# A change to a kernel

A Trainium2 kernel in raw Bass. Each change is traced through the code before it is run; then its result is given, and at the end why.

## The inputs

From the reference program:

~~~python
kernel_name = 'mk_seq_preln_d1_jaxref_r4_ef20d3'
_drawn_inputs = setup_inputs
def setup_inputs(seed: int=0):
    np.random.seed(seed)
    _w = jnp.asarray
    def _L0_attn_setup():
        import jax, jax.numpy as jnp
        import numpy as np
        B, L, DM, ED, N, R, K = (2, 256, 256, 512, 16, 64, 4)
        key = jax.random.key(seed)
        ks = jax.random.split(key, 8)
        s = 0.02
        x = jax.random.normal(ks[0], (B, L, DM), jnp.float32)
        in_proj_w = jax.random.normal(ks[1], (2 * ED, DM), jnp.float32) * s
        conv_w = jax.random.normal(ks[2], (ED, 1, K), jnp.float32) * 0.3
        x_proj_w = jax.random.normal(ks[3], (R + 2 * N, ED), jnp.float32) * s
        dt_proj_w = jax.random.normal(ks[4], (ED, R), jnp.float32) * R ** (-0.5)
        dt_proj_b = jax.random.uniform(ks[5], (ED,), jnp.float32, minval=-4.6, maxval=-2.3)
        A_log = jnp.log(jnp.tile(jnp.arange(1, N + 1, dtype=jnp.float32), (ED, 1)))
        D = jnp.ones((ED,), jnp.float32)
        out_proj_w = jax.random.normal(ks[6], (DM, ED), jnp.float32) * s
        return dict(x=x, in_proj_w=in_proj_w, conv_w=conv_w, x_proj_w=x_proj_w, dt_proj_w=dt_proj_w, dt_proj_b=dt_proj_b, A_log=A_log, D=D, out_proj_w=out_proj_w)
    _L0_attn_in = _L0_attn_setup()
    def _L0_ffn_setup():
        import jax, jax.numpy as jnp
        import numpy as np
        D_MODEL = 256
        EXPERT_DIM = 128
        N_EXPERTS = 8
        TOP_K = 2
        def _sq_relu(h):
            return jnp.square(jax.nn.relu(h))
        key = jax.random.key(seed)
        ks = jax.random.split(key, 6)
        s = 0.02
        x = jax.random.normal(ks[0], (2, 512, D_MODEL), dtype=jnp.float32)
        Ws1 = jax.random.normal(ks[1], (D_MODEL, EXPERT_DIM), dtype=jnp.float32) * s
        Ws2 = jax.random.normal(ks[2], (EXPERT_DIM, D_MODEL), dtype=jnp.float32) * s
        W1 = jax.random.normal(ks[3], (N_EXPERTS, D_MODEL, EXPERT_DIM), dtype=jnp.float32) * s
        W2 = jax.random.normal(ks[4], (N_EXPERTS, EXPERT_DIM, D_MODEL), dtype=jnp.float32) * s
        Wr = jax.random.normal(ks[5], (D_MODEL, N_EXPERTS), dtype=jnp.float32) * s
        return {'x': x, 'Ws1': Ws1, 'Ws2': Ws2, 'W1': W1, 'W2': W2, 'Wr': Wr}
    _L0_ffn_in = _L0_ffn_setup()
    _d = {'L0_attn_x': _L0_attn_in['x'], 'L0_attn_in_proj_w': _L0_attn_in['in_proj_w'], 'L0_attn_conv_w': _L0_attn_in['conv_w'], 'L0_attn_x_proj_w': _L0_attn_in['x_proj_w'], 'L0_attn_dt_proj_w': _L0_attn_in['dt_proj_w'], 'L0_attn_dt_proj_b': _L0_attn_in['dt_proj_b'], 'L0_attn_A_log': _L0_attn_in['A_log'], 'L0_attn_D': _L0_attn_in['D'], 'L0_attn_out_proj_w': _L0_attn_in['out_proj_w'], 'L0_ffn_Ws1': _L0_ffn_in['Ws1'], 'L0_ffn_Ws2': _L0_ffn_in['Ws2'], 'L0_ffn_W1': _L0_ffn_in['W1'], 'L0_ffn_W2': _L0_ffn_in['W2'], 'L0_ffn_Wr': _L0_ffn_in['Wr']}
    _x0 = _d['L0_attn_x']
    _d['L0_attn_x'] = jax.random.normal(jax.random.fold_in(jax.random.key(seed), 1), (8, 1024, 256), dtype=_x0.dtype)
    del _x0
    return _d
def setup_inputs(seed=0):
    import zlib
    import numpy as np
    out = dict(_drawn_inputs(seed))
    spreads = {'L0_attn_D': (1.0, 0.2)}
    factors = {}
    for name, (base, spread) in spreads.items():
        noise = np.random.default_rng([zlib.crc32(name.encode()), seed]).standard_normal(out[name].shape)
        drawn = base * np.exp(spread * noise) if base else spread * noise
        out[name] = jnp.asarray(drawn.astype(out[name].dtype))
    for name, factor in factors.items():
        out[name] = (out[name] * factor).astype(out[name].dtype)
    return out
~~~

## The kernel

This version passes the check below. Parts that the changes do not touch are left out, as marked.

~~~python
from contextlib import ExitStack
import concourse.bass as bass
from concourse import mybir
F32 = mybir.dt.float32
I32 = mybir.dt.int32
ALU = mybir.AluOpType
ACT = mybir.ActivationFunctionType
P = 128
CH = 512
EPS = 1e-5
EXPS = "natural_log_exp_and_others"
BANK_A = {0: [("z", 0, 3)], 2: [("o", -2, 1)], 4: [("yt", -1, 3)], 7: [("z", 1, 0)], 10: [("ut", 0, 2)], 11: [("res", -1, 1)],
# ... lines 13 to 30 left out
def mamba_moe(nc, x, in_wT, conv_w, x_wT, dt_wT, dt_b, A_log, D, out_wT, Ws1, Ws2, W1, W2, Wr, out):
    NB, L, DM = x.shape
    ED = out_wT.shape[0]
    N = A_log.shape[1]
    K = conv_w.shape[2]
    R = dt_wT.shape[0]
    F = Ws1.shape[1]
    NE = Wr.shape[1]
    G = ED // P
    KD = DM // P
    TB = CH // P
    HV = L // CH
    NQ = NB * HV
    FX = R + 2 * N
    Q = 2
    RT = 4
    KT = P // RT
    J = CH // P
    NP = N // Q
    S = G * NP
    NR = N // RT
    QC = G * NR
    DR, HR, XR, BR, UR, LD = 6, 5, 6, 8, 2, 3
# ... lines 54 to 62 left out
    with ExitStack() as ctx:
# ... lines 64 to 67 left out
        def sem(name):
            return ctx.enter_context(nc.semaphore(name))
# ... lines 70 to 76 left out
        w_out = sb("w_out", [P, G, DM])
        w_hr = sb("w_hr", [P, KD, F + NE])
        w_s2 = sb("w_s2", [P, DM])
        ident = sb("ident", [P, P])
        mask = sb("mask", [P, KT])
        mhalf = sb("mhalf", [P, 2 * TB])
        minus = sb("minus", [P, 2 * TB])
# ... lines 84 to 86 left out
        xt = sb("xt", [P, TB, DM])
# ... lines 88 to 91 left out
        xnT = [sb(f"xnT{i}", [P, KD, CH]) for i in range(2)]
        xp = sb("xp", [P, G, K - 1 + CH])
        xc = sb("xc", [P, XR, CH])
        gate = [sb(f"gate{i}", [P, TB, ED]) for i in range(2)]
# ... lines 96 to 101 left out
        cb = sb("cb", [P, N, CH])
        da = sb("da", [P, DR, Q, CH])
        hs = sb("hs", [P, HR, Q, CH])
        hlast = sb("hlast", [P, G, N])
        first = sb("first", [P, G, N])
        ygT = sb("ygT", [P, G, CH])
        x1 = sb("x1", [P, TB, DM])
        st2 = sb("st2", [P, TB, 6])
        mv2, ve2, rstd2, neg2, shift2 = (mv_b[:, TB:2 * TB, :], ve_b[:, TB:2 * TB], rstd_b[:, TB:2 * TB],
                                         neg_b[:, TB:2 * TB], shift_b[:, TB:2 * TB])
        x2n = sb("x2n", [P, TB, DM])
# ... lines 113 to 118 stand in the diff
        is_top = sb("is_top", [P, NQ, TB, NE])
        den = sb("den", [P, NQ, TB])
        prob = sb("prob", [P, NQ, TB, NE])
        any_c = sb("any_c", [P, 2])
        any_p = sb("any_p", [P, 1])
        flag = sb("flag", [1, 1], I32)
        BX = pb("BX", RT * CH)
        Y = [pb("Y0"), pb("Y1")]
        PA, PB = pb("PA"), pb("PB")
        def x_in(c):
            return x2n if c == 1 else x1 if c == 2 else xt
        def bank_of(stage, c, i):
            if (stage, c, i) == ("dt", 0, 1):
                return BX[:, CH:2 * CH], 0, s_d1, s_d1_out
            if (stage, c, i) in a_use:
                return PA, a_use[stage, c, i], s_pa, s_pa_out
            return PB, b_use[stage, c, i], s_pb, s_pb_out
# ... lines 136 to 138 left out
        def released(stage, c, i):
            _, n, _, out = bank_of(stage, c, i)
            return out, n + 1
        BOTH = (1, NQ - 4)
        def shifted2(c):
            return (s_sh, c + 5) if c + 1 <= BOTH[1] else (s_sh2, c + 1 - BOTH[1])
        def conv_bank(v):
            return Y[1] if v == G + 1 else Y[(v + 1) % 2]
        s_win, s_wt, s_x, s_xr = sem("s_win"), sem("s_wt"), sem("s_x"), sem("s_xr")
        s_x1, s_x2 = sem("s_x1"), sem("s_x2")
        s_cst, s_cb, s_x2o, s_out = sem("s_cst"), sem("s_cb"), sem("s_x2o"), sem("s_out")
        s_const, s_ident, s_aneg, s_mask, s_wdt = (sem("s_const"), sem("s_ident"), sem("s_aneg"), sem("s_mask"),
                                                   sem("s_wdt"))
        s_x0, s_sc0, s_tap0, s_xc0 = sem("s_x0"), sem("s_sc0"), sem("s_tap0"), sem("s_xc0")
        s_z0, s_z0_out = sem("s_z0"), sem("s_z0_out")
        s_xn0, s_wc, s_d1, s_d1_out = sem("s_xn0"), sem("s_wc"), sem("s_d1"), sem("s_d1_out")
        s_da, s_bx, s_scan, s_hl, s_y0, s_hc, s_y, s_gm = (sem("s_da"), sem("s_bx"), sem("s_scan"), sem("s_hl"),
                                                           sem("s_y0"), sem("s_hc"), sem("s_y"), sem("s_gm"))
        s_dec, s_cr = sem("s_dec"), sem("s_cr")
        s_pa, s_pa_out, s_pb, s_pb_out = sem("s_pa"), sem("s_pa_out"), sem("s_pb"), sem("s_pb_out")
        s_st, s_mv, s_ve, s_rs, s_neg, s_sh, s_xn = (sem("s_st"), sem("s_mv"), sem("s_ve"), sem("s_rs"),
                                                     sem("s_neg"), sem("s_sh"), sem("s_xn"))
        s_yx, s_yx_out, s_zero, s_bdd = sem("s_yx"), sem("s_yx_out"), sem("s_zero"), sem("s_bdd")
        s_halo, s_xp, s_tap, s_xc, s_gate, s_abs, s_ex, s_ln, s_u, s_xcd, s_bd = (
            sem("s_halo"), sem("s_xp"), sem("s_tap"), sem("s_xc"), sem("s_gate"), sem("s_abs"), sem("s_ex"), sem("s_ln"), sem("s_u"),
            sem("s_xcd"), sem("s_bd"))
        s_st2, s_mv2, s_ve2, s_rs2, s_neg2, s_sh2, s_xn2 = (
            sem("s_st2"), sem("s_mv2"), sem("s_ve2"), sem("s_rs2"), sem("s_neg2"), sem("s_sh2"),
            sem("s_xn2"))
        s_max, s_ist, s_gap, s_ge, s_den, s_prob, s_relu, s_h = (
            sem("s_max"), sem("s_ist"), sem("s_gap"), sem("s_ge"), sem("s_den"), sem("s_prob"), sem("s_relu"),
            sem("s_h"))
        e_sp, e_sp_out, e_yt, e_yt_out, e_o, e_res, e_xn = (sem("e_sp"), sem("e_sp_out"), sem("e_yt"), sem("e_yt_out"),
                                                            sem("e_o"), sem("e_res"), sem("e_xn"))
# ... lines 173 to 178 stand in the diff
            sem("r_out"))
        r_mv = sem("r_mv")
        def pe_bx(e, m):
            c, i = divmod(m, QC)
            g, p = divmod(i, NR)
            e.wait_ge(s_scan, RT * m)
# ... lines 185 to 191 left out
            for j in range(J):
                for q in range(RT):
                    rows = slice(q * KT, (q + 1) * KT)
                    mm = e.matmul(BX[:, q * CH + j * P:q * CH + (j + 1) * P], uT[rows, g, j, :],
# ... lines 196 to 198 left out
        def pe_skip(e, c, g):
            m = G * c + g
            e.wait_ge(s_gm, max(0, m - 1))
# ... lines 202 to 206 left out
            for t in range(TB):
                mm = e.matmul(Y[m % 2][:, t * P:(t + 1) * P], xc[:, m % XR, t * P:(t + 1) * P], ident[:, :],
                              is_transpose=True, start=(t == 0), stop=False, skip_group_check=True)
            mm.then_inc(s_y0, 1)
        def pe_sum(e, k):
            c, i = divmod(k, S)
            g, p = divmod(i, NP)
            e.wait_ge(s_hc, k + 1)
            for q in range(Q):
                for t in range(TB):
                    mm = e.matmul(Y[(G * c + g) % 2][:, t * P:(t + 1) * P], hs[:, k % HR, q, t * P:(t + 1) * P],
                                  ident[:, :], is_transpose=True, start=False,
                                  stop=(p == NP - 1 and q == Q - 1), skip_group_check=True)
            mm.then_inc(s_y, 1)
# ... lines 221 to 237 left out
        def pe_xp(e, v):
# ... lines 239 to 243 left out
            else:
                e.wait_ge(s_gm, v - G - 2)
            if g == 0:
                for kk in range(KD):
                    e.wait_ge(*released("trc", c, kk))
# ... lines 249 to 252 left out
        def pe_xp_first(e, g):
            for kk in range(KD):
                if g == 0:
                    e.wait_ge(*released("trc", 0, kk))
# ... lines 257 to 259 left out
        def pe_z_first(e, t, parts=range(2)):
# ... lines 261 to 302 left out
        def pe_yt(e, c, g):
            bank, n, done, out = bank_of("yt", c, g)
            e.wait_ge(out, n)
            e.wait_ge(s_gm, G * c + g + 1)
# ... lines 307 to 309 left out
        def pe_out(e, c, t, lo=0, hi=G):
            kk, t2 = divmod(t, 2)
            bank, n, done, out = bank_of("res", c, kk)
            if t2 == 0 and lo == 0:
                e.wait_ge(out, n)
                for g in range(2, G):
                    e.wait_ge(*released("yt", c, g))
# ... lines 317 to 321 left out
        def pe_otr(e, c, kk):
# ... lines 323 to 325 left out
            for t in range(TB):
                mm = e.transpose(bank[:, t * P:(t + 1) * P], x2n[:, t, kk * P:(kk + 1) * P], ident[:, :])
            mm.then_inc(done, 1)
        def pe_hidden(e, c, kk):
            bank, n, done, out = bank_of("hl", c, kk)
            e.wait_ge(out, n)
            e.wait_ge(*released("otr", c, 1))
            for t2 in range(2):
                t = 2 * kk + t2
                for k2 in range(KD):
                    mm = e.matmul(bank[:, t2 * (F + NE):(t2 + 1) * (F + NE)], x2T[:, k2, t * P:(t + 1) * P], w_hr[:, k2, :],
                                  start=(k2 == 0), stop=(k2 == KD - 1))
            mm.then_inc(done, 1)
        def pe_htr(e, c):
            e.wait_ge(s_pb_out, b_use["ht", c, 0])
            e.wait_ge(s_relu, 2 * (c + 1))
            for t in range(TB):
                mm = e.transpose(PB[:, t * P:(t + 1) * P], h_tok[:, t, :], ident[:, :])
            mm.then_inc(s_pb, 1)
        def pe_shared(e, c, kk):
            bank, n, done, out = bank_of("o", c, kk)
            e.wait_ge(out, n)
            e.wait_ge(s_pb_out, b_use["ht", c, 0] + 1)
            for t2 in range(2):
                t = 2 * kk + t2
                mm = e.matmul(bank[:, t2 * DM:(t2 + 1) * DM], hT[:, t * P:(t + 1) * P], w_s2[:, :], start=True,
# ... lines 352 to 374 stand in the diff
            for _ in range(n):
                e.matmul(Y[(m + 1) % 2][:, 0:P], ident[:, :], ident[:, :], start=True, stop=True)
        def tensor(e):
            e.wait_ge(s_ident, 1)
            for _ in range(24):
                e.matmul(Y[1][:, 0:P], ident[:, :], ident[:, :], start=True, stop=True)
            pe_trc_first(e)
            for _ in range(3):
                e.matmul(Y[1][:, 0:P], ident[:, :], ident[:, :], start=True, stop=True)
# ... lines 384 to 404 left out
            for c in range(NQ):
                for s in range(S):
# ... lines 407 to 473 left out
                    if k >= 2:
                        pe_sum(e, k - 2)
# ... lines 476 to 483 left out
                    if s == 30 and c == NQ - 1:
                        pe_yt(e, c, 2)
                    if c == 0 and s in (25, 27):
                        e.wait_ge(*released("bt", 1, 0))
                        for _ in range(5):
# ... lines 489 to 529 stand in the diff
                    for kk in range(KD):
                        mm = e.matmul(BX[:, lo:lo + F + NE], x2T[:, kk, t * P:(t + 1) * P], w_hr[:, kk, :],
                                      start=(kk == 0), stop=(kk == KD - 1))
                mm.then_inc(e_hl, 1)
            for h in range(2):
# ... lines 535 to 548 stand in the diff
            e.matmul(Y[0][0:1, 0:1], any_p[:, :], ones[:, :], start=True, stop=True).then_inc(s_any, 1)
        def act_exp(e, k, parts=range(2)):
            c, i = divmod(k, S)
            g, p = divmod(i, NP)
            e.wait_ge(s_scan, max(0, Q * (k - DR + 1)))
            h = c % HV
            if p == 0:
                _, n, _, out = bank_of("dt", c, g)
                e.wait_ge(out, n + 1)
                if h:
                    e.wait_ge(s_cr, S * (c // HV))
                    e.activation(first[:, g, :], a_neg[:, g, :], ACT.Exp, scale=delta[:, g, 0:1]).then_inc(s_dec, 1)
            for q in parts:
                n = Q * p + q
                e.activation(da[:, k % DR, q, h:], delta[:, g, h:], ACT.Exp,
                             scale=a_neg[:, g, n:n + 1]).then_inc(s_da, 1)
        def act_norm(e, c):
            e.wait_ge(s_sh, c + 1)
            for t in range(TB):
                ins = e.activation(x_in(c)[:, t, :], x_in(c)[:, t, :], ACT.Identity, bias=shift[:, t:t + 1], scale=rstd[:, t:t + 1])
            ins.then_inc(s_xn, 1)
# ... lines 570 to 588 left out
        def act_xp(e, v):
# ... lines 590 to 595 left out
            e.activation(bank[:, :], bank[:, :], ACT.Copy, scale=w_conv[:, g, K - 1:K]).then_inc(s_tap, 1)
        def act_xp_first(e, g):
# ... lines 598 to 602 left out
            e.activation(bank, bank, ACT.Copy, scale=w_conv[:, g, K - 1:K]).then_inc(s_sc0, 1)
# ... lines 604 to 606 left out
        def act_z_first(e, t):
            e.wait_ge(s_z0, {2: 4, 3: 3}.get(t, t + 1))
            e.activation(gate[0][:, t, :], Y[t % 2][:, :], ACT.Copy).then_inc(s_z0_out, 1)
        def act_z(e, c, t):
            bank, n, done, out = bank_of("z", c, t)
            e.wait_ge(done, n + 1)
            if t == 0 and c >= 2:
                for g in range(2, G):
                    e.wait_ge(*written("yt", c - 2, g))
            e.activation(gate[c % 2][:, t, :], bank[:, :], ACT.Copy).then_inc(out, 1)
# ... lines 617 to 622 left out
        def act_silu_z(e, c):
            if c == 0:
                e.wait_ge(s_z0_out, TB)
            else:
                for t in range(TB):
                    e.wait_ge(*released("z", c, t))
            e.activation(gate[c % 2][:, :, :], gate[c % 2][:, :, :], ACT.Silu).then_inc(s_gate, 1)
# ... lines 630 to 674 left out
        def act_norm2(e, c):
# ... lines 676 to 681 left out
            for t in range(TB):
                ins = e.activation(x2n[:, t, :], x1[:, t, :], ACT.Identity, bias=shift2[:, t:t + 1],
                                   scale=rstd2[:, t:t + 1])
# ... lines 685 to 707 left out
        def scalar(e):
# ... lines 709 to 711 left out
            for t in range(TB):
                e.activation(xt[:, t, :], xt[:, t, :], ACT.Identity, bias=shift[:, t:t + 1],
                             scale=rstd[:, t:t + 1]).then_inc(s_xn0 if t < TB - 1 else s_xn, 1)
# ... lines 715 to 747 left out
            for c in range(NQ):
                for s in range(S):
# ... lines 750 to 808 left out
                    if 0 <= k + DR - 1 < S * NQ:
# ... lines 810 to 826 left out
                        act_dbc(e, c + 1)
                    if s == 21:
                        act_yt(e, c, 1)
                        act_skip(e, c, 3)
                    if s == 31 and on(c + 3):
# ... lines 832 to 849 stand in the diff
                e.activation(x2T[:, :, h * CH // 2:(h + 1) * CH // 2],
                             BX[:, (2 + h) * CH:(3 + h) * CH].rearrange("p (k t) -> p k t", k=KD),
# ... lines 852 to 863 stand in the diff
            c, i = divmod(k, S)
            g, p = divmod(i, NP)
            e.wait_ge(s_bx, k // 2 + 1)
            e.wait_ge(s_y, max(0, k - HR + 1))
            if c % HV:
                e.wait_ge(s_cr, S * (c // HV) + i + 1)
            for q in range(Q):
                n = Q * p + q
                e.wait_ge(s_da, Q * k + q + 1)
                e.tensor_tensor_scan(hs[:, k % HR, q, :], da[:, k % DR, q, :],
                                     BX[:, :].rearrange("p (t n) -> p n t", n=RT)[:, n % RT, :],
                                     float(c % HV), ALU.mult, ALU.add).then_inc(s_scan, 1)
# ... lines 876 to 890 left out
        def dve_tap(e, v, kk):
# ... lines 892 to 899 left out
            if kk < K - 2:
                e.scalar_tensor_tensor(out=bank[:, :], in0=xp[:, g, kk:kk + CH], scalar=w_conv[:, g, kk:kk + 1],
                                       in1=bank[:, :], op0=ALU.mult, op1=ALU.add).then_inc(s_tap, 1)
            else:
                e.wait_ge(s_y0, max(0, v - XR + 1))
                e.scalar_tensor_tensor(out=xc[:, v % XR, :], in0=xp[:, g, kk:kk + CH], scalar=w_conv[:, g, kk:kk + 1],
                                       in1=bank[:, :], op0=ALU.mult, op1=ALU.add).then_inc(s_yx_out, 1)
        def dve_tap_first(e, g, kk):
# ... lines 908 to 912 left out
            if kk < K - 2:
                e.scalar_tensor_tensor(out=bank, in0=xp[:, g, kk:kk + CH], scalar=w_conv[:, g, kk:kk + 1], in1=bank,
                                       op0=ALU.mult, op1=ALU.add).then_inc(s_tap0, 1)
            else:
                e.scalar_tensor_tensor(out=xc[:, g, :], in0=xp[:, g, kk:kk + CH], scalar=w_conv[:, g, kk:kk + 1],
                                       in1=bank, op0=ALU.mult, op1=ALU.add).then_inc(s_xc0, 1)
        def dve_stats2(e, c, kk):
            e.wait_ge(*released("res", c, kk))
            for t in (2 * kk, 2 * kk + 1):
                e.bn_stats(st2[:, t, :], x1[:, t, :]).then_inc(s_st2, 1)
        def dve_aggr2(e, c):
# ... lines 924 to 926 left out
            for t in range(TB):
                e.bn_aggr(mv2[:, t, :], st2[:, t, :]).then_inc(s_mv2, 1)
        def dve_delta(e, c, g):
            m = G * c + g
            e.wait_ge(s_ln, m + 1)
            if c:
                e.wait_ge(s_da, Q * (S * (c - 1) + NP * (g + 1)))
                e.wait_ge(s_u, m - G + 1)
            bank, _, _, out = bank_of("dt", c, g)
            e.scalar_tensor_tensor(out=delta[:, g, :], in0=bank[:, :], scalar=0.0, in1=u[:, m % UR, :], op0=ALU.max,
                                   op1=ALU.add).then_inc(out, 1)
        def dve_bd(e, p):
            if p == 0:
                e.wait_ge(*written("bt", 0, 0))
            lo = R + RT * p
            b_p = PA[:, 0:J * FX].rearrange("p (j f) -> p j f", j=J)[:, :, lo:lo + RT]
            e.tensor_tensor(
# ... lines 944 to 946 left out
                ALU.mult).then_inc(s_bd, 1)
# ... lines 948 to 950 left out
        def dve_gate(e, c, g):
            m = G * c + g
            part = gate[c % 2][:, :, g * P:(g + 1) * P]
            e.wait_ge(s_y, S * c + NP * (g + 1))
            e.wait_ge(s_gate, c + 1)
            e.tensor_tensor(part, part, Y[m % 2][:, :].rearrange("p (t c) -> p t c", t=TB), ALU.mult).then_inc(s_gm, 1)
        def dve_residual(e, c, kk):
# ... lines 958 to 960 left out
            e.tensor_tensor(x1[:, 2 * kk:2 * kk + 2, :], x1[:, 2 * kk:2 * kk + 2, :],
                            bank[:, :].rearrange("p (t d) -> p t d", t=2), ALU.add).then_inc(out, 1)
        def dve_top(e, c, kk):
# ... lines 964 to 968 left out
            for t2 in range(2):
                e.max(top8[:, 2 * kk + t2, :], lg[:, t2, :]).then_inc(s_max, 1)
# ... lines 971 to 973 left out
        def dve_prob(e, lo, hi):
            n = 2 if hi == NQ else 0
            e.wait_ge(s_den, hi)
            if lo == 0:
                for kk in range(2):
                    e.wait_ge(*released("hl", hi - 1, kk))
            e.scalar_tensor_tensor(out=prob[:, lo:hi, :, :].rearrange("p q t n -> p (q t) n"),
                                   in0=den[:, lo:hi, :].rearrange("p q (t o) -> p (q t) o", o=1).broadcast_to(
                                       [P, (hi - lo) * TB, NE]),
                                   scalar=1.0, in1=is_top[:, lo:hi, :, :].rearrange("p q t n -> p (q t) n"), op0=ALU.is_le,
                                   op1=ALU.mult).then_inc(s_prob, 1)
            e.wait_ge(s_prob, n + 1)
# ... lines 986 to 992 stand in the diff
                            bank.rearrange("p (t d) -> p t d", t=2), ALU.add).then_inc(e_sp_out, 1)
        def dve_shared(e, c, kk):
            bank, n, done, out = bank_of("o", c, kk)
            e.wait_ge(done, n + 1)
            e.wait_ge(s_xn2, c + 1)
            e.tensor_tensor(x1[:, 2 * kk:2 * kk + 2, :], x1[:, 2 * kk:2 * kk + 2, :],
                            bank[:, :].rearrange("p (t d) -> p t d", t=2), ALU.add).then_inc(out, 1)
        def vector(e):
            e.wait_ge(s_ident, 1)
            e.tensor_reduce(mask[:, :], ident[:, :].rearrange("p (q t) -> p t q", q=RT), mybir.AxisListType.X,
                            ALU.add).then_inc(s_mask, 1)
# ... lines 1004 to 1019 left out
            e.tensor_copy(dbc[0:FX, :].rearrange("f (j q t) -> f q j t", j=J, q=RT),
                          PA[0:FX, :].rearrange("f (q j t) -> f q j t", j=J, q=RT)).then_inc(s_pa_out, 1)
# ... lines 1022 to 1027 left out
            e.tensor_tensor(u[:, 0, :].rearrange("p (j q t) -> p q j t", j=J, q=RT),
                            delta[:, 0, :].rearrange("p (q j t) -> p q j t", j=J, q=RT),
                            xc[:, 0, :].rearrange("p (q j t) -> p q j t", j=J, q=RT), ALU.mult).then_inc(s_u, 1)
# ... lines 1031 to 1034 left out
            for c in range(NQ):
                for s in range(S):
# ... lines 1037 to 1076 left out
                    if s in (11, 19, 27):
                        dve_gate(e, c, s // NP - 1)
# ... lines 1079 to 1095 left out
                            dve_stats(e, c + 3, 0)
                            dve_stats(e, c + 3, 1)
                        if s == 21:
                            dve_aggr(e, c + 3)
                    if on(c + 1):
                        if s == 25:
# ... lines 1102 to 1115 stand in the diff
                    e.bn_stats(st2[:, t, :], xt[:, t, :]).then_inc(s_st2, 1)
                e.wait_ge(s_st2, TB * (NQ - 1) + 2 * (h + 1))
# ... lines 1118 to 1123 stand in the diff
                e.wait_ge(e_relu, h + 1)
                e.wait_ge(s_gap, NQ - 1)
                for t2 in range(2):
                    e.max(top8[:, 2 * h + t2, :], lg[:, t2, :]).then_inc(s_max, 1)
                e.wait_ge(s_max, TB * (NQ - 1) + 2 * (h + 1))
                e.tensor_tensor(is_top[:, NQ - 1, 2 * h:2 * h + 2, :], lg,
                                top8[:, 2 * h:2 * h + 2, 0:1].broadcast_to([P, 2, NE]), ALU.is_ge).then_inc(e_top, 1)
            e.wait_ge(e_top, 2)
            dve_prob(e, NQ - 1, NQ)
            e.wait_ge(s_prob, 4)
# ... lines 1134 to 1140 stand in the diff
            e.tensor_scalar(flag[:, :], Y[0][0:1, 0:1], 1.0, None, ALU.min).then_inc(s_flag, 1)
        def pool_times_c(e, k):
            c, i = divmod(k, S)
            g, p = divmod(i, NP)
            e.wait_ge(s_scan, Q * (k + 1))
            if c % HV == 0:
                e.wait_ge(s_cr, S * (c // HV))
                e.tensor_copy(hlast[:, g, Q * p:Q * p + Q], hs[:, k % HR, :, CH - 1]).then_inc(s_hl, 1)
                e.wait_ge(s_hl, S * (c // HV) + i + 1)
            if g == 0 and p % 2 == 0:
                e.wait_ge(s_cb, 16 * (NP // 2 * c + p // 2 + 1))
            e.tensor_tensor(hs[:, k % HR, :, :], hs[:, k % HR, :, :], cb[:, Q * p:Q * p + Q, :],
                            ALU.mult).then_inc(s_hc, 1)
        def pool_carry(e, k):
            c, i = divmod(k, S)
            g, p = divmod(i, NP)
            e.wait_ge(s_scan, Q * (k - DR + 1))
            e.wait_ge(s_dec, G * (c // HV) + g + 1)
            e.wait_ge(s_hl, S * (c // HV) + i + 1)
            e.tensor_tensor(da[:, k % DR, :, 0], first[:, g, Q * p:Q * p + Q], hlast[:, g, Q * p:Q * p + Q],
                            ALU.mult).then_inc(s_cr, 1)
        def pool_u(e, c, g):
# ... lines 1163 to 1166 left out
            e.tensor_tensor(u[:, m % UR, :].rearrange("p (j q t) -> p q j t", j=J, q=RT),
                            delta[:, g, :].rearrange("p (q j t) -> p q j t", j=J, q=RT),
                            xc[:, m % XR, :].rearrange("p (q j t) -> p q j t", j=J, q=RT), ALU.mult).then_inc(s_u, 1)
        def pool_rstd(e, c):
# ... lines 1171 to 1177 left out
            e.tensor_tensor(ve_b[:, 0:n], mv_b[:, 0:n, 1], epsv[:, 0:n], ALU.add).then_inc(s_ve, 1)
            e.tensor_tensor(neg_b[:, 0:n], mv_b[:, 0:n, 0], minus[:, 0:n], ALU.mult).then_inc(s_neg, 1)
# ... lines 1180 to 1183 left out
            e.tensor_tensor(shift_b[:, 0:n], neg_b[:, 0:n], rstd_b[:, 0:n], ALU.mult).then_inc(s_sh, 1)
        def pool_rstd2(e, c):
# ... lines 1186 to 1188 left out
            e.tensor_tensor(ve2, mv2[:, :, 1], epsv[:, 0:TB], ALU.add).then_inc(s_ve2, 1)
            e.tensor_tensor(neg2, mv2[:, :, 0], minus[:, 0:TB], ALU.mult).then_inc(s_neg2, 1)
            e.wait_ge(s_ve2, n)
            e.tensor_tensor(rstd2, ve2, mhalf[:, 0:TB], ALU.pow).then_inc(s_rs2, 1)
            e.wait_ge(s_neg2, n)
            e.wait_ge(s_rs2, n)
            e.tensor_tensor(shift2, neg2, rstd2, ALU.mult).then_inc(s_sh2, 1)
        def pool_gap(e, c):
            e.wait_ge(s_max, TB * (c + 1))
            e.wait_ge(s_ge, c)
            e.tensor_tensor(gap[:, :], top8[:, :, 1], top8[:, :, 0], ALU.subtract).then_inc(s_gap, 1)
        def gpsimd(e):
            e.memset(ident[:, :], 0.0).then_inc(s_const, 1)
            e.memset(halo0[:, :, :], 0.0).then_inc(s_const, 1)
            e.memset(mhalf[:, :], -0.5).then_inc(s_const, 1)
            e.memset(minus[:, :], -1.0).then_inc(s_const, 1)
# ... lines 1205 to 1207 left out
            e.affine_select(out=ident[:, :], in_=ident[:, :], compare_op=ALU.not_equal, fill=1.0, base=0,
# ... lines 1209 to 1215 left out
            e.wait_ge(s_u, 1)
            pool_u(e, 0, 1)
            for c in range(NQ):
                for s in range(S):
                    k = S * c + s
# ... lines 1221 to 1227 stand in the diff
                            pool_u(e, c, 3)
                    if on(c + 1):
                        if s == 25:
                            pool_u(e, c + 1, 0)
                        if s == 31:
                            pool_u(e, c + 1, 1)
                    if s == 21 and c > BOTH[1]:
                        pool_rstd2(e, c - 1)
                    if s == 30 and on(c - 1):
# ... lines 1237 to 1253 stand in the diff
                for kk in range(KD):
                    _, n, done, _ = bank_of("trc", c - 1 if c > 3 else 0, kk)
                    e.wait_ge(done, n + 1)
            e.dma_start(x_in(c)[:, :, :], x_v[c]).then_inc(s_x1 if c == 1 else s_x2 if c == 2 else s_x, 16)
        def sp_c(e, c):
            e.wait_ge(s_pa_out, a_use["dbc", c, 0] + 1)
            if c >= 2:
                e.wait_ge(s_cb, 16 * 4 * (c - 1))
            for q in range(RT):
                e.dma_start(c_dram[c % HV].rearrange("n (q j t) -> n q j t", j=J, q=RT)[:, q, :, :],
                            dbc[R + N:FX, :].rearrange("n (j q t) -> n q j t", j=J, q=RT)[:, q, :, :]).then_inc(s_cst, 16)
        def sp_bd(e, c):
            e.wait_ge(*released("bt", c, 0))
# ... lines 1267 to 1270 left out
            lo = NR * c % BR
            for t in range(KT):
                e.dma_start(bd[t:P:KT, lo:lo + NR, :, t, :],
                            bt[t:P:KT, :, :, :]).then_inc(s_bdd, 16)
        def sp_cb(e, c, j):
            e.wait_ge(s_cst, 16 * RT * (c + 1))
            if on(c - 1):
                e.wait_ge(s_hc, S * (c - 1) + NP * (G - 1) + 2 * j + 2)
            if c or j:
                e.wait_ge(s_cb, 16 * (4 * c + j))
            e.dma_start(cb[:, 4 * j:4 * j + 4, :],
                        c_dram[c % HV, 4 * j:4 * j + 4, :].partition_broadcast(P)).then_inc(s_cb, 16)
# ... lines 1283 to 1288 left out
        def sp_x2(e, c):
            for kk in range(KD):
                e.wait_ge(*released("otr", c, kk))
            e.dma_start(x2_dram[c], x2T[:, :, :]).then_inc(s_x2o, 16)
        def sp_out(e, c):
            for kk in range(2):
                e.wait_ge(*released("o", c, kk))
            e.dma_start(out_v[c], x1[:, :, :]).then_inc(s_out, 16)
        def sync(e):
# ... lines 1298 to 1308 left out
            e.dma_start(w_out[:, :, :], out_wT.rearrange("(g p) d -> p g d", p=P)).then_inc(s_wt, 16)
            e.dma_start(w_hr[:, :, 0:F], Ws1.rearrange("(k p) f -> p k f", p=P)).then_inc(s_wt, 16)
            e.dma_start(w_s2[:, :], Ws2).then_inc(s_wt, 16)
# ... lines 1312 to 1316 left out
            for c in range(NQ):
                for s in range(S):
# ... lines 1319 to 1326 left out
                    if s == 16 and c == NQ - 1:
                        for kk in range(KD):
# ... lines 1329 to 1331 left out
                        e.dma_start(xt[:, :, :], x_v[c]).then_inc(s_xr, 16)
# ... lines 1333 to 1342 left out
            e.wait_ge(e_sp_out, 2)
# ... lines 1344 to 1346 left out
            for h in range(2):
                e.wait_ge(e_add, h + 1)
                e.dma_start(out_v[NQ - 1][:, 2 * h:2 * h + 2, :], xt[:, 2 * h:2 * h + 2, :]).then_inc(s_out, 16)
        wr1 = cb[:, :, :].rearrange("p n t -> p (n t)")[:, 0:NE * KD * F].rearrange("p (e k f) -> p e k f", e=NE, k=KD)
        wr2 = cb[:, :, :].rearrange("p n t -> p (n t)")[:, NE * KD * F:NE * KD * F + NE * DM].rearrange(
            "p (e d) -> p e d", e=NE)
# ... lines 1353 to 1359 stand in the diff
                e.wait_ge(r_re, NE * c)
                e.wait_ge(r_add, TB * NE * c)
                e.dma_start(xnT[0][:, :, :], x2_dram[c]).then_inc(r_x, 16)
                e.wait_ge(r_out, 16 * c)
                e.dma_start(x1[:, :, :], out_v[c]).then_inc(r_acc, 16)
# ... lines 1365 to 1367 left out
        def routed_tensor(e):
            e.wait_ge(r_w, 32)
            with e.Fori(0, NQ) as c:
                e.wait_ge(r_x, 16 * c + 16)
                for i in range(NE):
                    if i:
                        e.wait_ge(r_re, NE * c + i)
                    for kk in range(KD):
                        mm = e.matmul(PA[:, :], wr1[:, i, kk, :], xnT[0][:, kk, :], start=(kk == 0), stop=(kk == KD - 1))
# ... lines 1377 to 1380 left out
                    for t in range(TB):
                        mm = e.matmul(Y[t // 2][:, (t % 2) * DM:(t % 2 + 1) * DM], hT[:, t * P:(t + 1) * P], wr2[:, i, :],
                                      start=True, stop=True)
                    mm.then_inc(r_y, 1)
        def routed_scalar(e):
            with e.Fori(0, NQ) as c:
                for i in range(NE):
# ... lines 1388 to 1390 left out
                    e.activation(hT[:, :], PA[:, :], ACT.Relu).then_inc(r_re, 1)
                    e.wait_ge(r_re, NE * c + i + 1)
                    e.activation(hT[:, :], hT[:, :], ACT.Square).then_inc(r_sq, 1)
        def routed_vector(e):
            rest = da[:, :, :, :].rearrange("p k q t -> p (k q t)")[:, 0:(NQ - 1) * TB * NE].rearrange(
                "p (c t n) -> p c t n", c=NQ - 1, t=TB)
            with e.Fori(0, NQ) as c:
                e.wait_ge(r_acc, 16 * c + 16)
                for i in range(NE):
# ... lines 1400 to 1402 left out
                    for t in range(TB):
                        e.scalar_tensor_tensor(
                            out=x1[:, t, :], in0=Y[t // 2][:, (t % 2) * DM:(t % 2 + 1) * DM],
                            scalar=prob[:, 0, t, i:i + 1], in1=x1[:, t, :], op0=ALU.mult,
                            op1=ALU.add).then_inc(r_add, 1)
# ... lines 1408 to 1468 left out
~~~

## The check

Each version is built for the chip and then run in the instruction-level simulator with its race detector on. The run must end, and the outputs must be finite and agree with the reference within bounds. A version can fail by a data race, a semaphore race, a deadlock, NaN or inf, wrong values, a read of memory that it has not written, or a refusal by the build. The simulator fills memory that was never written with NaN and refuses most reads of bytes that still belong to an earlier tile.

## Change 1, to the kernel above

~~~diff
--- before.py
+++ after.py
@@ -113,6 +113,9 @@
         x2T = sb("x2T", [P, KD, CH])
         h_tok = x2n[:, :, :].rearrange("p t d -> p (t d)")[:, 0:CH].rearrange("p (t f) -> p t f", t=TB)
         hT = x2n[:, :, :].rearrange("p t d -> p (t d)")[:, CH:2 * CH]
+        x2n_l = da[:, 0, :, :].rearrange("p q t -> p (q t)").rearrange("p (t d) -> p t d", t=TB)
+        h_tok_l = da[:, 1, 0, :].rearrange("p (t f) -> p t f", t=TB)
+        hT_l = da[:, 1, 1, :]
         top8 = sb("top8", [P, TB, 8])
         gap = sb("gap", [P, TB])
         gap_e = sb("gap_e", [P, TB])
@@ -173,6 +176,7 @@
         e_tr, e_tr_out, e_hl, e_relu, e_top, e_ht, e_ht_out, e_sh, e_add = (
             sem("e_tr"), sem("e_tr_out"), sem("e_hl"), sem("e_relu"), sem("e_top"), sem("e_ht"), sem("e_ht_out"),
             sem("e_sh"), sem("e_add"))
+        e_hc, e_hd, e_gm, e_xnd = sem("e_hc"), sem("e_hd"), sem("e_gm"), sem("e_xnd")
         s_any, s_flag = sem("s_any"), sem("s_flag")
         r_w, r_x, r_acc, r_h, r_re, r_sq, r_y, r_add, r_out = (
             sem("r_w"), sem("r_x"), sem("r_acc"), sem("r_h"), sem("r_re"), sem("r_sq"), sem("r_y"), sem("r_add"),
@@ -352,23 +356,34 @@
                               stop=True)
             mm.then_inc(done, 1)
         def pe_shared_prev(e, kk):
-            bank = Y[0][:, :] if kk == 0 else BX[:, CH:2 * CH]
+            bank = PA[:, :] if kk == 0 else Y[1][:, :]
             for t2 in range(2):
                 t = 2 * kk + t2
                 mm = e.matmul(bank[:, t2 * DM:(t2 + 1) * DM], hT[:, t * P:(t + 1) * P], w_s2[:, :], start=True,
                               stop=True)
             mm.then_inc(e_sp, 1)
-        def pe_out_last(e, h, groups):
+        def pe_sum_part(e, k, q):
+            p = k % NP
+            if (k, q) == (S * NQ - 1, 1):
+                e.wait_ge(e_hd, 1)
+            else:
+                e.wait_ge(e_hc, Q * (k - S * NQ + 2) + q + 1)
+            for t in range(TB):
+                mm = e.matmul(Y[1][:, t * P:(t + 1) * P], hs[:, k % HR, q, t * P:(t + 1) * P], ident[:, :],
+                              is_transpose=True, start=False, stop=(p == NP - 1 and q == Q - 1), skip_group_check=True)
+            if q == Q - 1:
+                mm.then_inc(s_y, 1)
+        def pe_out_last(e, h, groups, parts=range(2)):
             for g in groups:
-                for t2 in range(2):
+                for t2 in parts:
                     t = 2 * h + t2
-                    mm = e.matmul((PA, PB)[h][:, t2 * DM:(t2 + 1) * DM], ygT[:, g, t * P:(t + 1) * P], w_out[:, g, :],
+                    mm = e.matmul((Y[0], PB)[h][:, t2 * DM:(t2 + 1) * DM], ygT[:, g, t * P:(t + 1) * P], w_out[:, g, :],
                                   start=(g == 0 and t2 == 0), stop=(g == G - 1), skip_group_check=True)
             if g == G - 1:
                 mm.then_inc(e_o, 1)
         def pe_warm(e, n):
             for _ in range(n):
-                e.matmul(Y[1][:, 0:P], ident[:, :], ident[:, :], start=True, stop=True)
+                e.matmul(BX[:, CH:CH + P], ident[:, :], ident[:, :], start=True, stop=True)
         def pe_fill(e, c, s, n):
             m = G * c + (s - 2) // NP
             e.wait_ge(s_gm, m)
@@ -489,41 +504,52 @@
                             e.matmul(PA[:, 0:P], ident[:, :], ident[:, :], start=True, stop=True)
                     if c == NQ - 2 and s in (23, 29):
                         pe_fill(e, c, s, 5)
-                    if c == NQ - 1 and s in (5, 7, 13, 17, 21, 23, 29):
+                    if c == NQ - 1 and s in (5, 7, 13, 17, 21, 23):
                         pe_fill(e, c, s, 4 if s == 21 else 6)
+                    if c == NQ - 1 and s == 29:
+                        e.wait_ge(s_gm, G * NQ - 1)
+                        for g in range(2):
+                            e.wait_ge(*released("yt", c, g))
+                        pe_out_last(e, 0, (0, 1))
                     if s % 2 and 0 <= k + 1 < S * NQ:
                         pe_bx(e, (k + 1) // 2)
             e.wait_ge(s_pa_out, len(a_use))
             e.wait_ge(s_pb_out, len(b_use))
-            e.wait_ge(s_gm, G * NQ - 1)
+            pe_out_last(e, 1, (0,))
+            pe_out_last(e, 0, (2,))
+            for k in (S * NQ - 2, S * NQ - 1):
+                for q in range(Q):
+                    pe_sum_part(e, k, q)
+            pe_out_last(e, 1, (1,), (0,))
+            for h in range(2):
+                e.wait_ge(e_gm, h + 1)
+                for t in (2 * h, 2 * h + 1):
+                    lo = h * CH + (t % 2) * P
+                    mm = e.transpose(BX[:, lo:lo + P], gate[(NQ - 1) % 2][:, t, (G - 1) * P:G * P], ident[:, :])
+                mm.then_inc(e_yt, 1)
+            pe_out_last(e, 1, (1,), (1,))
+            e.wait_ge(e_yt_out, 1)
+            pe_out_last(e, 0, (G - 1,))
+            pe_out_last(e, 1, (2,))
+            e.wait_ge(e_yt_out, 2)
+            pe_out_last(e, 1, (G - 1,))
             pe_shared_prev(e, 0)
-            pe_out_last(e, 0, range(G - 1))
-            pe_sum(e, S * NQ - 2)
-            pe_out_last(e, 1, (0,))
-            pe_sum(e, S * NQ - 1)
-            pe_out_last(e, 1, (1,))
-            e.wait_ge(s_gm, G * NQ)
-            for t in range(TB):
-                mm = e.transpose(BX[:, t * P:(t + 1) * P], gate[(NQ - 1) % 2][:, t, (G - 1) * P:G * P], ident[:, :])
-            mm.then_inc(e_yt, 1)
-            pe_out_last(e, 1, (2,))
-            for h in range(2):
-                e.wait_ge(e_yt_out, h + 1)
-                pe_out_last(e, h, (G - 1,))
+            pe_warm(e, 2)
+            e.wait_ge(e_xn, 1)
+            for kk in range(KD):
+                for t in range(2):
+                    lo = 2 * CH + kk * CH // 2 + t * P
+                    mm = e.transpose(BX[:, lo:lo + P], x2n_l[:, t, kk * P:(kk + 1) * P], ident[:, :])
+            mm.then_inc(e_tr, 1)
             pe_shared_prev(e, 1)
-            pe_warm(e, 12)
-            for h in range(2):
-                if h:
-                    pe_warm(e, 2)
-                e.wait_ge(e_xn, h + 1)
-                for kk in range(KD):
-                    for t in (2 * h, 2 * h + 1):
-                        lo = (2 + h) * CH + kk * CH // 2 + (t % 2) * P
-                        mm = e.transpose(BX[:, lo:lo + P], x2n[:, t, kk * P:(kk + 1) * P], ident[:, :])
-                mm.then_inc(e_tr, 1)
+            e.wait_ge(e_xnd, 1)
+            for kk in range(KD):
+                for t in range(2, 4):
+                    lo = 3 * CH + kk * CH // 2 + (t % 2) * P
+                    mm = e.transpose(BX[:, lo:lo + P], x2n_l[:, t, kk * P:(kk + 1) * P], ident[:, :])
+            mm.then_inc(e_tr, 1)
             for h in range(2):
                 e.wait_ge(e_tr_out, h + 1)
-                e.wait_ge(e_sp_out, 2)
                 for t2 in range(2):
                     t = 2 * h + t2
                     lo = h * CH + t2 * (F + NE)
@@ -535,14 +561,15 @@
                 e.wait_ge(e_relu, h + 1)
                 for t2 in range(2):
                     lo = (2 + h) * CH + t2 * P
-                    mm = e.transpose(BX[:, lo:lo + P], h_tok[:, 2 * h + t2, :], ident[:, :])
+                    mm = e.transpose(BX[:, lo:lo + P], h_tok_l[:, 2 * h + t2, :], ident[:, :])
                 mm.then_inc(e_ht, 1)
             for h in range(2):
                 e.wait_ge(e_ht_out, h + 1)
-                e.wait_ge(e_res, h + 1)
+                e.wait_ge(e_res, 2)
+                e.wait_ge(e_sp_out, 2)
                 for t2 in range(2):
                     t = 2 * h + t2
-                    mm = e.matmul((PA, PB)[h][:, t2 * DM:(t2 + 1) * DM], hT[:, t * P:(t + 1) * P], w_s2[:, :], start=True,
+                    mm = e.matmul((PA, PB)[h][:, t2 * DM:(t2 + 1) * DM], hT_l[:, t * P:(t + 1) * P], w_s2[:, :], start=True,
                                   stop=True)
                 mm.then_inc(e_sh, 1)
             e.wait_ge(s_any, 1)
@@ -832,18 +859,16 @@
                         act_norm(e, c + 3)
                     if s == 31 and on(c - 1):
                         act_gap(e, c - 1)
-            e.wait_ge(e_yt, 1)
             e.wait_ge(s_pa, a_use["res", NQ - 2, 1] + 1)
             for h in range(2):
-                e.activation(ygT[:, G - 1, h * CH // 2:(h + 1) * CH // 2], BX[:, h * CH // 2:(h + 1) * CH // 2],
+                e.wait_ge(e_yt, h + 1)
+                e.activation(ygT[:, G - 1, h * CH // 2:(h + 1) * CH // 2], BX[:, h * CH:h * CH + CH // 2],
                              ACT.Copy).then_inc(e_yt_out, 1)
-            e.wait_ge(e_sp, 2)
-            for h in range(2):
-                e.wait_ge(s_sh2, NQ - BOTH[1] + h)
-                for t in (2 * h, 2 * h + 1):
-                    ins = e.activation(x2n[:, t, :], xt[:, t, :], ACT.Identity, bias=shift2[:, t:t + 1],
-                                       scale=rstd2[:, t:t + 1])
-                ins.then_inc(e_xn, 1)
+            e.wait_ge(s_sh2, NQ - BOTH[1])
+            for t in range(2):
+                ins = e.activation(x2n_l[:, t, :], xt[:, t, :], ACT.Identity, bias=shift2[:, t:t + 1],
+                                   scale=rstd2[:, t:t + 1])
+            ins.then_inc(e_xn, 1)
             e.wait_ge(s_x2o, 16 * (NQ - 1))
             for h in range(2):
                 e.wait_ge(e_tr, h + 1)
@@ -852,12 +877,12 @@
                              ACT.Copy).then_inc(e_tr_out, 1)
             for h in range(2):
                 e.wait_ge(e_hl, h + 1)
-                e.activation(h_tok[:, 2 * h:2 * h + 2, :],
+                e.activation(h_tok_l[:, 2 * h:2 * h + 2, :],
                              BX[:, h * CH:h * CH + 2 * (F + NE)].rearrange("p (t f) -> p t f", t=2)[:, :, 0:F],
                              ACT.Relu).then_inc(e_relu, 1)
             for h in range(2):
                 e.wait_ge(e_ht, h + 1)
-                e.activation(hT[:, h * CH // 2:(h + 1) * CH // 2], BX[:, (2 + h) * CH:(2 + h) * CH + 2 * P],
+                e.activation(hT_l[:, h * CH // 2:(h + 1) * CH // 2], BX[:, (2 + h) * CH:(2 + h) * CH + 2 * P],
                              ACT.Square).then_inc(e_ht_out, 1)
             act_gap(e, NQ - 1)
         def dve_scan(e, k):
@@ -986,7 +1011,7 @@
             e.tensor_reduce(any_c[:, n // 2:n // 2 + 1], prob[:, lo:hi, :, :].rearrange("p q t n -> p (q t n)"),
                             mybir.AxisListType.X, ALU.max).then_inc(s_prob, 1)
         def dve_shared_prev(e, kk):
-            bank = Y[0][:, :] if kk == 0 else BX[:, CH:2 * CH]
+            bank = PA[:, :] if kk == 0 else Y[1][:, :]
             e.wait_ge(e_sp, kk + 1)
             e.wait_ge(s_xn2, NQ - 1)
             e.tensor_tensor(x1[:, 2 * kk:2 * kk + 2, :], x1[:, 2 * kk:2 * kk + 2, :],
@@ -1102,14 +1127,22 @@
                             dve_delta(e, c + 1, 0)
                         if s == 31:
                             dve_delta(e, c + 1, 1)
-            dve_shared_prev(e, 0)
+            e.wait_ge(s_scan, Q * S * NQ)
+            e.wait_ge(s_cb, 16 * (NP // 2) * NQ)
+            e.tensor_tensor(hs[:, (S * NQ - 1) % HR, 1, :], hs[:, (S * NQ - 1) % HR, 1, :], cb[:, N - 1, :],
+                            ALU.mult).then_inc(e_hd, 1)
+            e.wait_ge(s_y, S * NQ)
+            e.wait_ge(s_gate, NQ)
+            for h in range(2):
+                part = gate[(NQ - 1) % 2][:, 2 * h:2 * h + 2, (G - 1) * P:G * P]
+                e.tensor_tensor(part, part, Y[1][:, h * CH // 2:(h + 1) * CH // 2].rearrange("p (t c) -> p t c", t=2),
+                                ALU.mult).then_inc(e_gm, 1)
             dve_prob(e, 0, NQ - 1)
-            dve_gate(e, NQ - 1, G - 1)
             e.wait_ge(s_xr, 16 * NQ)
             for h in range(2):
                 e.wait_ge(e_o, h + 1)
                 e.tensor_tensor(xt[:, 2 * h:2 * h + 2, :], xt[:, 2 * h:2 * h + 2, :],
-                                (PA, PB)[h][:, :].rearrange("p (t d) -> p t d", t=2), ALU.add).then_inc(e_res, 1)
+                                (Y[0], PB)[h][:, :].rearrange("p (t d) -> p t d", t=2), ALU.add).then_inc(e_res, 1)
                 e.wait_ge(e_res, h + 1)
                 e.wait_ge(s_mv2, TB * (NQ - 1))
                 for t in (2 * h, 2 * h + 1):
@@ -1118,6 +1151,11 @@
                 e.wait_ge(*shifted2(NQ - 2))
                 for t in (2 * h, 2 * h + 1):
                     e.bn_aggr(mv2[:, t, :], st2[:, t, :]).then_inc(s_mv2, 1)
+            dve_shared_prev(e, 0)
+            e.wait_ge(s_rs2, NQ - BOTH[1] + 1)
+            for t in range(2, 4):
+                ins = e.tensor_scalar(x2n_l[:, t, :], xt[:, t, :], mv2[:, t, 0:1], rstd2[:, t:t + 1], ALU.subtract, ALU.mult)
+            ins.then_inc(e_xnd, 1)
             dve_shared_prev(e, 1)
             for h in range(2):
                 lg = BX[:, h * CH:h * CH + 2 * (F + NE)].rearrange("p (t f) -> p t f", t=2)[:, :, F:F + NE]
@@ -1134,7 +1172,8 @@
             e.tensor_reduce(any_p[:, :], any_c[:, :], mybir.AxisListType.X, ALU.max).then_inc(s_any, 1)
             for h in range(2):
                 e.wait_ge(e_sh, h + 1)
-                e.wait_ge(e_xn, h + 1)
+                e.wait_ge(e_xn, 1)
+                e.wait_ge(e_xnd, 1)
                 e.tensor_tensor(xt[:, 2 * h:2 * h + 2, :], xt[:, 2 * h:2 * h + 2, :],
                                 (PA, PB)[h][:, :].rearrange("p (t d) -> p t d", t=2), ALU.add).then_inc(e_add, 1)
             e.wait_ge(s_any, 2)
@@ -1221,7 +1260,8 @@
                     if on(c):
                         if (k + LD) // S % HV and k + LD < S * NQ:
                             pool_carry(e, k + LD)
-                        pool_times_c(e, k)
+                        if k < S * NQ - 2:
+                            pool_times_c(e, k)
                         if s == 7:
                             pool_u(e, c, 2)
                         if s == 17:
@@ -1237,17 +1277,25 @@
                         pool_gap(e, c - 1)
                     if s == 21 and on(c + 3):
                         pool_rstd(e, c + 3)
+            for i in range(3):
+                k, q = S * NQ - 2 + i // Q, i % Q
+                e.wait_ge(s_scan, Q * k + q + 1)
+                e.wait_ge(s_cb, 16 * (NP // 2) * NQ)
+                e.tensor_tensor(hs[:, k % HR, q, :], hs[:, k % HR, q, :], cb[:, Q * (k % NP) + q, :],
+                                ALU.mult).then_inc(e_hc, 1)
             e.wait_ge(s_xn2, NQ - 1)
             for h in range(2):
                 part = slice(2 * h, 2 * h + 2)
                 e.wait_ge(s_mv2, TB * (NQ - 1) + 2 * (h + 1))
                 e.tensor_tensor(ve2[:, part], mv2[:, part, 1], epsv[:, part], ALU.add).then_inc(s_ve2, 1)
-                e.tensor_tensor(neg2[:, part], mv2[:, part, 0], minus[:, part], ALU.mult).then_inc(s_neg2, 1)
+                if h == 0:
+                    e.tensor_tensor(neg2[:, part], mv2[:, part, 0], minus[:, part], ALU.mult).then_inc(s_neg2, 1)
                 e.wait_ge(s_ve2, NQ - BOTH[1] + h)
                 e.tensor_tensor(rstd2[:, part], ve2[:, part], mhalf[:, part], ALU.pow).then_inc(s_rs2, 1)
-                e.wait_ge(s_neg2, NQ - BOTH[1] + h)
-                e.wait_ge(s_rs2, NQ - BOTH[1] + h)
-                e.tensor_tensor(shift2[:, part], neg2[:, part], rstd2[:, part], ALU.mult).then_inc(s_sh2, 1)
+                if h == 0:
+                    e.wait_ge(s_neg2, NQ - BOTH[1])
+                    e.wait_ge(s_rs2, NQ - BOTH[1])
+                    e.tensor_tensor(shift2[:, part], neg2[:, part], rstd2[:, part], ALU.mult).then_inc(s_sh2, 1)
             pool_gap(e, NQ - 1)
         def sp_x(e, c):
             if c > 2:
@@ -1353,7 +1401,9 @@
         def routed_sync(e):
             e.wait_ge(s_out, 16 * (NQ + 1))
             e.wait_ge(s_x2o, 16 * NQ)
-            e.wait_ge(s_hc, S * NQ)
+            e.wait_ge(s_hc, S * NQ - 2)
+            e.wait_ge(e_hc, 3)
+            e.wait_ge(e_hd, 1)
             e.dma_start(wr1, W1.rearrange("e (k p) f -> p e k f", p=P)).then_inc(r_w, 16)
             e.dma_start(wr2, W2.rearrange("e f d -> f e d")).then_inc(r_w, 16)
             for c in range(NQ):
~~~

### Trace

1. Hunks in order.
- Views `x2n_l` (da slot 0), `h_tok_l` (da slot 1, q 0), `hT_l` (da slot 1, q 1).
- New semaphores `e_hc, e_hd, e_gm, e_xnd`.
- `pe_shared_prev` banks become PA and Y[1]; new `pe_sum_part` on Y[1]; `pe_out_last` uses Y[0]/PB with `parts`; `pe_warm` goes to BX bank 1.
- PE step 29 of the last chunk: the fill is replaced by part of `pe_out_last`. PE tail reordered; `e_sp_out` wait moved; `e_res` wait becomes 2.
- ACT tail: `e_yt` per half, norm of t = 0, 1 only, new views.
- DVE tail: `e_hd` multiply, split gate (`e_gm`), `dve_shared_prev(e, 0)` moved, norm of t = 2, 3 (`e_xnd`).
- Pool: `pool_times_c` for k < 510 only, three split multiplies, `neg2`/`shift2` for h = 0 only.
- `routed_sync` waits.

2. Constants: NQ = 8·1024/512 = 16, S = 32, S·NQ = 512, G = 4, NP = 8, Q = 2, HR = 5, DR = 6, BOTH[1] = 12. The views hold [128, 4, 256], [128, 4, 128] and [128, 512], which match 1024, 512 and 512 elements. No SBUF is added.

3. Split sums. In the loop `pe_sum(e, k - 2)` ends with k = 509, waiting `s_hc` ≥ 510; Pool gives 510 increments (k = 0..509). `pe_sum_part` waits `e_hc` ≥ 1, 2 for k = 510, then 3 for (511, 0), then `e_hd` ≥ 1 for (511, 1). Pool's i = 0, 1, 2 are (510,0), (510,1), (511,0), so the counts match. cb rows are 2·6 = 12, 13, then 14; DVE takes `cb[:, N - 1, :]` = 15. Slots are 0 and 1 of hs, disjoint by q. Each multiply waits for its scan (1021, 1022, 1023; DVE 1024) and `s_cb` ≥ 16·4·16 = 1024, the full count. `s_y` gains two, reaching 512, which is what DVE waits for. The sums' `stop` falls at p = 7, q = 1.

4. Could the DVE multiply and PE wait on each other? DVE issues `e_hd` before its `s_y` wait; Pool's three need scans already past and `s_cb` ≥ 1024, which DVE also waited for before `e_hd`. No cycle appears there.

5. Early output projection at k = 509. `e.wait_ge(s_gm, G * NQ - 1)` is 63, the same value the removed fill waited for: 60 + 27//8 = 63. DVE raises it in `dve_gate(e, c, 2)` at s = 27, needing `s_y` ≥ 504, raised by `pe_sum(503)` at s = 25. DVE's scans through 507 use BX number 253, issued at PE step 25, so PE at 29 does not starve them. `ygT` groups 0 and 1 are covered by `released("yt", c, g)`; `act_yt(e, c, 1)` stands at ACT step 21. Most of the ACT step for group 0 is left out, but the old tail's full-count waits relied on it too, and its increment cannot depend on step 29 through any printed line.

6. Does anything write Y[0] after step 29? The last group is m = 63, so its skip, sums and gate use Y[1]; the fill at 29 is gone, and `pe_warm` goes to BX. `pe_shared_prev(e, 0)` left Y[0] for PA. The remaining write in the tail is the `any_p` matmul, after `e_res` ≥ 2, by which time DVE has read Y[0]. Accumulation across the pause: only g = 0, t2 = 0 has start, clearing the bank's bits; t2 = 1 overwrites on clear bits, and later groups add. PB runs g0 both, g1 part 0, g1 part 1, g2, g3: complete and without a second start.

7. PA and Y[1] for `pe_shared_prev`. PA is clear by `s_pa_out` ≥ len(a_use). Y[1] was last read by the split gate; PE waited `e_gm` ≥ 2 earlier. The final shared matmul overwrites PA and PB after `e_res` ≥ 2 and `e_sp_out` ≥ 2, covering DVE's reads of PB and PA. Source `hT` is no longer overwritten by the last chunk, since ACT now writes `x2n_l` and `hT_l`; the dropped `e_sp` wait in ACT has nothing left to protect.

8. BX banks. All scans are done before `e_gm` rises (DVE waited 1024). Transposes for h = 0 go to bank 0 and h = 1 to bank 1, so ACT's copy of half 0 does not share a bank with PE's half 1. The Trainium skill's PSUM page makes a shared bank between engines an error even at disjoint columns; the split avoids this. `pe_warm` writes bank 1 after `e_yt_out` ≥ 2. Norm transposes use banks 2 and 3; while ACT copies bank 2, PE writes Y[1] and bank 3. Hidden matmuls into bank 0 or 1 follow ACT's reads, and the removed `e_sp_out` wait there guarded bank 1, no longer a shared-expert target. Transposes of `h_tok_l` into banks 2 and 3 follow `e_tr_out` ≥ 2.

9. Is da free when reused? Slot 0 was last used by k = 510, slot 1 by 511. ACT's write to `x2n_l` follows `s_sh2` ≥ 4, which follows Pool's `s_mv2` ≥ 62, which follows DVE's own wait for scan 1024. DVE's `x2n_l` write is after the same wait, and each scan waited for `s_da`. The routed `rest` overlaps slot 0, but routed work follows the final stores (`s_out`), after `e_add` and hence after all PE reads.

10. Statistics counters. `pool_rstd2` ran at c = 13, 14, 15, so each counter starts at 3. Tail: ve2 4 and 5 against waits 4, 5; neg2 4; rs2 4 and 5; sh2 4. ACT waits `s_sh2` ≥ 4, DVE `s_rs2` ≥ 5. All are reachable, with no missing fifth `s_sh2` in a printed wait.

11. DVE norm: (xt − mean)·rstd equals the scale and shift form. Both pointer scalars are fp32, so they share one dtype, as the Trainium skill's VectorE page requires of a pair. `mv2` of the same engine is safe because `s_rs2` ≥ 5 follows Pool's wait for `s_mv2` ≥ 64; xt was waited as `e_res` ≥ 2. One increment covers two ops, on a queue the skill's PSUM page calls strict FIFO. The xt add then waits `e_xn` 1 and `e_xnd` 1, so ACT's reads are over.

12. Tail cycle check. PE reaches `e_o` 1, 2 after `e_yt_out`; DVE residuals and aggregates; Pool 4 and 5; ACT `e_xn`; PE raises `e_sp` 1 before waiting `e_xn`, and `e_sp` 2 before waiting `e_xnd`. DVE needs `e_sp` 1 before `e_xnd` and `e_sp` 2 after it. The order is acyclic.

13. `routed_sync`: `s_hc` ≥ 510, `e_hc` 3 and `e_hd` 1 cover every reader of cb before it is overwritten. A hidden wait for `s_hc` 512 or `s_gm` 64 cannot be excluded, but none is printed.

14. No fault was found. The riskiest new access is the early write of Y[0] at step 29, closed by `e.wait_ge(s_gm, G * NQ - 1)`; next is the reuse of da, closed by `e.wait_ge(s_scan, Q * S * NQ)`. The forecast is that the version passes.

Verdict before the run: it passes the check (chance of passing: 86 in 100).

### Result

The version passed the check.

## Why change 1 passed

A near version failed with a data race:

~~~text
PsumBankConflict: PSUM bank conflict (core 0): Activation READ(BX) and the earlier PE WRITE(BX) both use PSUM bank 0, partitions 0-31, and nothing orders them: the earlier instruction is PE instruction #10230 and engine Activation is only synchronized with PE instructions through #10228.
Prior Instruction I-26416 :  PE Matmult out=[dt.float32@BX_set+384:[[2048, 128], [1, 128]]] in=[dt.float32@ident_set:[[128, 128], [1, 128]], dt.float32@gate1_set+1920:[[2048, 128], [1, 128]]] start_tensor_calc=True stop_tensor_calc=True is_transpose=True tile_size=(128, 128) tile_position=(0, 0)  update:S[e_yt]++1
[cut]
~~~

From that version to this one:

~~~diff
--- before.py
+++ after.py
@@ -525,5 +525,6 @@
                 e.wait_ge(e_gm, h + 1)
                 for t in (2 * h, 2 * h + 1):
-                    mm = e.transpose(BX[:, t * P:(t + 1) * P], gate[(NQ - 1) % 2][:, t, (G - 1) * P:G * P], ident[:, :])
+                    lo = h * CH + (t % 2) * P
+                    mm = e.transpose(BX[:, lo:lo + P], gate[(NQ - 1) % 2][:, t, (G - 1) * P:G * P], ident[:, :])
                 mm.then_inc(e_yt, 1)
             pe_out_last(e, 1, (1,), (1,))
@@ -862,5 +863,5 @@
             for h in range(2):
                 e.wait_ge(e_yt, h + 1)
-                e.activation(ygT[:, G - 1, h * CH // 2:(h + 1) * CH // 2], BX[:, h * CH // 2:(h + 1) * CH // 2],
+                e.activation(ygT[:, G - 1, h * CH // 2:(h + 1) * CH // 2], BX[:, h * CH:h * CH + CH // 2],
                              ACT.Copy).then_inc(e_yt_out, 1)
             e.wait_ge(s_sh2, NQ - BOTH[1])
~~~

The tail now hands the last group's transposes to ScalarE by halves. PE signals `mm.then_inc(e_yt, 1)` after tokens t = 0, 1 and goes on to t = 2, 3, while ACT, after `e.wait_ge(e_yt, h + 1)`, copies half 0. Nothing orders that copy against PE's second pair, so the two must sit in different PSUM banks. `lo = h * CH + (t % 2) * P` does it: half 0 fills columns 0 to 255 (bank 0), half 1 columns 512 to 767 (bank 1), and ACT reads `BX[:, h * CH:h * CH + CH // 2]`.

The near version wrote `BX[:, t * P:(t + 1) * P]`, all four blocks in bank 0. Its message names the pair: a PE transpose writing `BX_set+384`, which is t = 3, and an ACT read of BX bank 0, with ACT synchronized only through PE #10228 while the write is #10230. Two instructions separate those, matching the t = 2 and t = 3 transposes after the first `e_yt` increment. The ACT read is the half-0 copy: the half-1 copy waits for `e_yt` 2, which this very write raises (`update:S[e_yt]++1`).

The columns are disjoint, yet the rule, from the PSUM skill page and the message, is per bank and 32-partition quadrant: two engines may not access one unordered.

On a chip. No chip run of this version is shown, and a pass in the simulator leaves that open.

The trace in hindsight. The forecast was right, and step 8 decided it: "the split avoids this" is exactly the difference from the near version. Step 14 ranked Y[0] and da as riskiest and did not name the bank split, though the near run shows that to be the tight spot. Recounted: 63 for `s_gm` at the early projection, 510 for `s_hc`, 3 for `e_hc`, and tail counters from 3 (c = 13, 14, 15) to 4 and 5 all hold. Step 5 rested partly on left-out lines for `act_yt` of group 0, and step 13 left hidden waits on `s_hc` or `s_gm` open; the passing run settles the first for the simulator, and the second only for waits on lines that ran, since the lines that use `flag` to choose the routed part are not printed.

To carry over. When one completion signal is split into halves so a second engine can start early, check that the half still being written lies in a different PSUM bank (or quadrant) from the half being read; disjoint columns of one bank are not enough.
